# A change to a kernel

A Trainium2 kernel in raw Bass. Each change is traced through the code before it is run; then its result is given, and at the end why.

## The inputs

From the reference program:

~~~python
kernel_name = 'mk_metaformer_d1_conv_nhwc128_r4_08b6ea'
~~~

The reference program's inputs, by name, type and shape:

~~~text
x: float32 [1, 128, 128, 32]
L0_conv_Z_mask_row: float32 [1, 128, 128]
L0_conv_ln1_w: float32 [32]
L0_conv_ln1_b: float32 [32]
L0_conv_lrp_w: float32 [64, 32]
L0_conv_lrp_b: float32 [64]
L0_conv_gate_w: float32 [64, 32]
L0_conv_gate_b: float32 [64]
L0_conv_og_w: float32 [32, 32]
L0_conv_og_b: float32 [32]
L0_conv_ln2_w: float32 [32]
L0_conv_ln2_b: float32 [32]
L0_conv_op_w: float32 [32, 32]
L0_conv_out_bias: float32 [32]
L0_ffn_router_w: float32 [32, 8]
L0_ffn_router_b: float32 [8]
L0_ffn_expert_w: float32 [8, 32, 32]
L0_ffn_expert_b: float32 [8, 32]
~~~

## The kernel

This version passes the check below. Parts that the changes do not touch are left out, as marked.

~~~python
from contextlib import ExitStack
import concourse.bass as bass
from concourse import mybir
P = 128
N = 128
C = 32
E = 8
R = P // C
F1 = 4 * C
G = 8
JG = N // G
W = JG * C
CH = JG // R
PARTS = 3
HG = G // 2
WARM = 9
STAY_WARM = 12
LN_C_EPS = 1e-6
LN_EPS = 1e-5
ALU = mybir.AluOpType
ACT = mybir.ActivationFunctionType
F32 = mybir.dt.float32
BF16 = mybir.dt.bfloat16
I32 = mybir.dt.int32
AX_X = mybir.AxisListType.X
HEAD = [("centre", P), ("z_scale", 1), ("z_bias", 1)]
NORM = [("ident", P), ("slot_mean", C), ("slot_first", P)]
EARLY = [("w1", F1), ("b1", F1), ("ln1_w", 1), ("ln1_b", 1), ("against_first", P), ("first", P)]
LATE = [("mask", N), ("w4", R * 2 * C), ("router", R * E), ("expert", 2 * C), ("expert_b", 2 * C),
        ("ln2_w", 1), ("ln2_b", 1), ("og_b", 1), ("out_b", 1), ("sel", 2 * R * P), ("slot", P),
        ("slot_bias", HG * C)]
CHOICE = [("pairs", P), ("versus", P), ("from_second", 1), ("beats", C), ("parts", PARTS * P)]
def columns(parts):
    at, out = 0, {}
    for name, width in parts:
        out[name] = (at, width)
        at += width
    return out, at
def bass_metaformer(nc, x_F, head, norm, early, late, choice, out):
# ... lines 40 to 44 left out
    with ExitStack() as ctx:
        def sb(name, width, dt=F32):
            return ctx.enter_context(nc.sbuf_tensor(name, [P, width], dt))
        def sem(name):
            return ctx.enter_context(nc.semaphore(name))
        def grid(ap, inner=C):
            return ap.rearrange("p (j c) -> p j c", c=inner)
        ps = ctx.enter_context(nc.psum_tensor("ps", [P, 8, 512], F32))
# ... lines 53 to 67 left out
        nmean, ssum, std = (stats[:, n * N:(n + 1) * N] for n in range(3))
# ... lines 69 to 88 left out
        rootT = [sb(f"rootT{h}", W) for h in range(2)]
        rootF = [sb(f"rootF{h}", W) for h in range(2)]
        stdF = [sb(f"stdF{h}", W) for h in range(2)]
        logitF = [sb(f"logitF{h}", W) for h in range(2)]
        root5 = sb("root5", N)
        warm_root = sb("warm_root", 1)
        def ecp(name):
            a, w = ecol[name]
            return early_sb[:, a:a + w]
        def lcp(name):
            a, w = lcol[name]
            return late_sb[:, a:a + w]
        def ccp(name):
            a, w = ccol[name]
            return choice_sb[:, a:a + w]
        def hcp(name):
            a, w = hcol[name]
            return head_sb[:, a:a + w]
        def ncp(name):
            a, w = ncol[name]
            return norm_sb[:, a:a + w]
        ident = ncp("ident")
        mask = lcp("mask")
        centre = hcp("centre")
        s_head = sem("head_loaded")
# ... lines 114 to 156 left out
        s_rf = sem("tri_root_F_ready")
        s_rb = sem("tri_root_spread")
        s_ts = sem("tri_scaled")
        s_g = sem("out_gate_multiplied")
        s_gs = sem("out_gate_ready")
# ... lines 162 to 192 left out
        s_wb = sem("weights_spread")
        s_wc = sem("spread_weights_copied")
        s_pr = sem("products_ready")
        s_pp = sem("pool_products_ready")
# ... lines 197 to 199 left out
        block = ctx.enter_context(nc.Block())
        def prod(slot, n):
            return (prod1, work)[slot][:, n * W:(n + 1) * W]
        POOL_N = [0, 2, 5]
        VECTOR_N = [n for n in range(2 * R) if n not in POOL_N]
        def expert_half(n):
            return n // R
        def token_of(n):
            return n % R
        def xrep(g, r, groups=1):
            at = r % 2 * HG * W + g % HG * W
            home = (lr[:, 2 * HG * W * (r // 2):2 * HG * W * (r // 2 + 1)] if g < HG else (tri, xk)[r // 2])
            return home[:, at:at + groups * W]
        def weight_part(h, part):
            return parts[h][:, part * W:(part + 1) * W]
        def col(tile, g):
            return tile[:, g * W:(g + 1) * W]
        def square_home(g):
            return col(gates, g % 4)
        def x1_square_home(g):
            homes = (rootT[0][:, :], logitF[1][:, :], w1[:, :], rootF[0][:, :])
            return col(ring, g) if g < HG else homes[g % HG]
        def by_chunk(tile, inner):
            return tile.rearrange("p (q g x) -> p g q x", q=CH, g=HG, x=C)[:, :, :, 0:inner]
        def by_group(tile, inner):
            return tile.rearrange("p (g q x) -> p g q x", g=HG, q=CH, x=inner)
        RING = [("t", 0), ("t", 1), ("g", 0), ("t", 2), ("t", 3), ("g", 1), ("g", 2), ("g", 3), ("root", 0), ("g", 4),
                ("g", 5), ("z", 0), ("z", 1), ("z", 2), ("z", 3), ("var", 0), ("logit", 0), ("root", 1),
                ("p", 0), ("p", 1), ("p", 2), ("p", 3), ("std", 0), ("wins", 0), ("back", 0), ("lead", 0), ("g", 6),
                ("g", 7), ("z", 4), ("z", 5), ("z", 6), ("z", 7), ("w", 0), ("var", 1), ("logit", 1), ("w", 1),
                ("w", 2), ("w", 3), ("std", 1), ("p", 4), ("p", 5), ("p", 6), ("p", 7), ("wins", 1), ("back", 1),
                ("lead", 1), ("y", 0), ("y", 1), ("w", 4), ("w", 5), ("y", 2), ("y", 3), ("w", 6), ("w", 7), ("y", 4),
                ("y", 5), ("y", 6), ("y", 7)]
        HELD = 4
        BY_VECTOR = [1, 3, 6, 7]
        CLOSED_BY_VECTOR = [1, 3, 7]
        X1_COPIED_BY_VECTOR = [1, 3, 5]
        def ring_bank(job):
            return ps[:, RING.index(job) % 4, :]
        def turn_bank(g):
            return ring_bank(("t", g)) if g < HG else ps[:, HELD + g % HG, :]
        def ring_wait(eng, job):
            k = RING.index(job)
            if k < 4:
                return
            kind, n = RING[k - 4]
            if kind == "t":
                if n in BY_VECTOR:
                    eng.wait_ge(s_f4v, BY_VECTOR.index(n) + 1)
                else:
                    eng.wait_ge(s_f4, copied_by_scalar(n))
                return
            if kind == "z":
                x1_copied(eng, n)
                return
            done = {"g": s_gs, "root": s_rf, "var": s_sf, "std": s_r5, "logit": s_lf,
                    "p": s_cmp, "wins": s_rm, "back": s_r2f, "lead": s_gap, "w": s_wf, "y": s_yf}[kind]
            eng.wait_ge(done, n + 1)
        def x1_copied(eng, *groups):
            by_vector = [sum(n <= g for n in X1_COPIED_BY_VECTOR) for g in groups if g in X1_COPIED_BY_VECTOR]
            by_scalar = [sum(n <= g and n not in X1_COPIED_BY_VECTOR for n in range(G))
                         for g in groups if g not in X1_COPIED_BY_VECTOR]
            if by_vector:
                eng.wait_ge(s_zfv, max(by_vector))
            if by_scalar:
                eng.wait_ge(s_zf, max(by_scalar))
        def copied_by_scalar(g):
            return sum(n <= g and n not in BY_VECTOR for n in range(G))
        def triF_ready(eng, g):
            if g in BY_VECTOR:
                eng.wait_ge(s_f4v, BY_VECTOR.index(g) + 1)
            else:
                eng.wait_ge(s_f4, copied_by_scalar(g))
        def wait(eng, semaphore, value):
            if not isinstance(value, int) or value > 0:
                eng.wait_ge(semaphore, value)
        HN = N // 2
        def tri_channels(b):
            v = grid(tri[:, :])[:, :, 4 * b:4 * b + 4].rearrange("p (u q h r) c -> p h u q r c", q=2, h=2, r=2)
            return [v[:, h] for h in range(2)]
        def product_channels(b):
            v = ps[:, b, :].rearrange("p (c u h q r) -> p h u q r c", c=4, h=2, q=2, r=2)
            return [v[:, h] for h in range(2)]
        def unit_bank(u):
            return 2 * (u % 4)
        def unit_out(u):
            b = unit_bank(u)
            return ps[:, b:b + 2, :].rearrange("p b (r f) -> p f (b r)", f=F1)
        def unit_gates(u):
            return grid(gates[:, u % 4 * W:(u % 4 + 1) * W], 8)
        def first_tokens(u):
            return slice(8 * u, 8 * u + 8)
        MASKED_BY_VECTOR = [3, 7, 11, 15]
        VAR_BANK, ROOT_BANK, W1_BANK = 4, 6, 5
        STD_BANK = [5, 7]
        def x_bank(g):
            return 7 if g == G - 1 else g % 4
        def spread_bank(g):
            return g
        @block.sync
        def _(sp):
            sp.dma_start(head_sb[:, :], head).then_inc(s_head, 16)
            for g in range(G):
                sp.dma_start(col(xi, g), col(x_F, g)).then_inc(s_x[g], 16)
                if g == 2:
                    sp.dma_start(norm_sb[:, :], norm).then_inc(s_norm, 16)
                if g == 5:
                    sp.dma_start(early_sb[:, :], early).then_inc(s_early, 16)
            sp.dma_start(late_sb[:, :], late).then_inc(s_late, 16)
            sp.dma_start(choice_sb[:, :], choice).then_inc(s_choice, 16)
            for h in range(2):
                sp.wait_ge(s_sf, h + 1)
                sp.wait_ge(s_l, h + 1)
                x1_copied(sp, *range(HG * h, HG * h + HG))
                for g in range(HG):
                    sp.dma_start(col(triF, HG * h + g)[0:P:C, :],
                                 stdF[h][C * g:C * g + C:E, :]).then_inc(s_xd[h], 16)
                sp.wait_ge(s_xd[h], 16 * HG)
                for p in (2 * h, 2 * h + 1):
                    for r in range(R):
                        to = xrep(2 * p, r, groups=2)
                        for e in range(R):
                            sp.dma_start(to[C * e:C * e + C, :],
                                         triF[C * r:C * r + C, 2 * p * W:(2 * p + 2) * W]).then_inc(s_xr[p][r], 16)
            for g in range(G):
                sp.wait_ge(s_yf, g + 1)
                sp.dma_start(out[:, g * W:(g + 1) * W], col(xi, g)).then_inc(s_out, 16)
            sp.wait_ge(s_out, 16 * G)
        @block.gpsimd
        def _(pool):
# ... lines 330 to 339 left out
            pool.wait_ge(s_late, 16)
            pool.tensor_scalar(w4in[:, :], lcp("w4")[:, P:2 * P], lcp("ln2_w"), None, ALU.mult).then_inc(s_p2, 1)
            def masked(u):
                if u in MASKED_BY_VECTOR:
                    return
                pool.wait_ge(s_gate, u + 1)
                pool.tensor_tensor(unit_gates(u), unit_gates(u),
                                   mask[:, first_tokens(u)].unsqueeze(1).broadcast_to([P, 2 * C, 8]),
                                   ALU.mult).then_inc(s_gm, 1)
            for u in range(2 * G):
                masked(u)
            def centred4(g):
                pool.wait_ge(s_tmean, g // 2 + 1)
                wait(pool, s_tvar, g - 3)
                pool.tensor_tensor(grid(square_home(g)), grid(col(tri, g)),
                                   nmean[:, g * JG:(g + 1) * JG].unsqueeze(2).broadcast_to([P, JG, C]),
                                   ALU.add).then_inc(s_cen, 1)
            def residual(g):
                triF_ready(pool, g)
                pool.wait_ge(s_x[g], 16)
                pool.tensor_tensor(col(xi, g), col(xi, g), col(triF, g), ALU.add).then_inc(s_resp, 1)
            def closed(g):
                pool.wait_ge(s_ug, g + 1)
                pool.wait_ge(s_resp, g + 1)
                pool.tensor_tensor(col(xi, g), col(xi, g), col(xk, g), ALU.add).then_inc(s_x1, 1)
            def root_of_each(h):
                pool.wait_ge(s_r5, h + 1)
                pool.tensor_copy(grid(rootE[:, :], E),
                                 root5[:, h * HN:(h + 1) * HN].unsqueeze(2).broadcast_to([P, HN, E])).then_inc(s_r5e, 1)
# ... lines 369 to 378 left out
            centred4(6)
            closed(0)
            centred4(7)
            closed(2)
            for g in range(4, G):
                residual(g)
            root_of_each(0)
            for g in range(4, G - 1):
                closed(g)
            def product(g, *numbers):
                for n in numbers:
                    a = POOL_N.index(n)
                    if a == 0:
                        wait(pool, s_y, g - 1)
                    pool.wait_ge(s_wc, len(POOL_N) * g + (a + 1))
                    pool.wait_ge(s_xr[g // 2][token_of(n)], 16 * R)
                    pool.tensor_tensor(prod(g % 2, n), wcopy[:, a * W:(a + 1) * W], xrep(g, token_of(n)),
                                       ALU.mult).then_inc(s_pp, 1)
            product(0, *POOL_N)
            root_of_each(1)
            for g in range(1, G):
                product(g, *POOL_N)
        @block.scalar
        def _(act):
            def load_roots():
                act.activation(warm_root[:, :], eps[:, :], ACT.Sqrt)
            def load_gates():
                act.activation(warm_root[:, :], eps[:, :], ACT.Sigmoid)
            def x_square(g):
                act.wait_ge(s_az, g + 1)
                act.activation(col(triF, g), ps[:, x_bank(g), :], ACT.Square).then_inc(s_asq, 1)
            def x_std(h):
                act.wait_ge(s_av, h + 1)
                act.activation(stdF[h][:, :], ps[:, VAR_BANK, :], ACT.Sqrt, bias=eps1[:, :],
                               scale=1.0 + LN_EPS).then_inc(s_as, 1)
            def x_root_copy(h):
                act.wait_ge(s_art, h + 1)
                act.activation(rootF[h][:, :], ps[:, ROOT_BANK, :], ACT.Copy).then_inc(s_arf, 1)
            def gate(u):
                act.wait_ge(s_proj, u + 1)
                act.activation(unit_gates(u), unit_out(u)[:, 0:2 * C, :], ACT.Sigmoid).then_inc(s_gate, 1)
# ... lines 420 to 437 left out
            for b in range(0, 8, 2):
                act.wait_ge(s_tri, b + 1)
                for to, product in zip(tri_channels(b), product_channels(b)):
                    act.activation(to, product, ACT.Copy).then_inc(s_trs, 1)
            def triF_copy(g):
                act.wait_ge(s_t4, g + 1)
                act.activation(col(triF, g), turn_bank(g), ACT.Copy).then_inc(s_f4, 1)
            def square4(g):
                act.wait_ge(s_cen, g + 1)
                act.activation(square_home(g), square_home(g), ACT.Square).then_inc(s_tsq, 1)
            def out_gate(g):
                act.wait_ge(s_g, g + 1)
                act.activation(col(xk, g), ring_bank(("g", g)), ACT.Sigmoid, bias=lcp("og_b")).then_inc(s_gs, 1)
            def tri_std(h):
                act.wait_ge(s_tvar, HG * (h + 1))
                act.activation(std[:, h * HN:(h + 1) * HN], ssum[:, h * HN:(h + 1) * HN], ACT.Sqrt,
                               bias=eps[:, :], scale=1.0 / C).then_inc(s_tstd, 1)
            def root_copy(h):
                act.wait_ge(s_rt, h + 1)
                act.activation(rootF[h][:, :], ring_bank(("root", h)), ACT.Copy).then_inc(s_rf, 1)
            def x1_square(g):
                act.wait_ge(s_z, g + 1)
                act.activation(x1_square_home(g), ring_bank(("z", g)), ACT.Square).then_inc(s_q5, 1)
            def x1_copy(g):
                act.wait_ge(s_z, g + 1)
                act.activation(col(triF, g), ring_bank(("z", g)), ACT.Copy).then_inc(s_zf, 1)
            def x1_std(h):
                act.wait_ge(s_v5, h + 1)
                act.activation(stdF[h][:, :], ring_bank(("var", h)), ACT.Sqrt, bias=eps[:, :]).then_inc(s_sf, 1)
            def logit_copy(h):
                act.wait_ge(s_l, h + 1)
                act.activation(logitF[h][:, :], ring_bank(("logit", h)), ACT.Copy).then_inc(s_lf, 1)
            def root_back_copy(h):
                act.wait_ge(s_r2, h + 1)
                act.activation(root2F[h][:, :], ring_bank(("back", h)), ACT.Copy).then_inc(s_r2f, 1)
            def probabilities(h):
                act.wait_ge(s_gap, h + 1)
                act.activation(weight[h][:, :], weight[h][:, :], ACT.Sigmoid).then_inc(s_sig, 1)
            def round_part(h, part):
                act.wait_ge(s_rem[h], part + 1)
                act.activation(weight_part(h, part), weight[h][:, :], ACT.Copy).then_inc(s_part[h], 1)
            def w3_copy(g):
                act.wait_ge(s_wt, g + 1)
                act.activation(col(w3F, g), ring_bank(("w", g)), ACT.Copy).then_inc(s_wf, 1)
            def weights_copy(g, a):
                act.wait_ge(s_wb, 8 * g + (POOL_N[a] + 1))
                wait(act, s_pp, len(POOL_N) * g + (a + 1 - len(POOL_N)))
                act.activation(wcopy[:, a * W:(a + 1) * W], ps[:, HELD + POOL_N[a] % 4, :], ACT.Copy)\
                   .then_inc(s_wc, 1)
            triF_copy(0)
            square4(0)
            triF_copy(2)
            out_gate(0)
            square4(1)
            out_gate(1)
            square4(2)
            square4(3)
# ... lines 495 to 500 left out
            square4(5)
            out_gate(2)
            out_gate(3)
            out_gate(4)
            square4(6)
            out_gate(5)
            load_roots()
            x1_square(0)
            square4(7)
            x1_square(1)
            x1_copy(0)
            x1_square(2)
            x1_square(3)
            x1_copy(2)
            tri_std(1)
            x1_std(0)
            root_copy(1)
            logit_copy(0)
            load_gates()
            out_gate(6)
            root_back_copy(0)
            probabilities(0)
            out_gate(7)
            load_roots()
            round_part(0, 0)
            x1_square(4)
            round_part(0, 1)
            x1_copy(4)
            x1_square(5)
            round_part(0, 2)
            x1_square(6)
            x1_copy(6)
            w3_copy(0)
            x1_square(7)
            x1_copy(7)
            weights_copy(0, 0)
            weights_copy(0, 1)
            x1_std(1)
            w3_copy(1)
            weights_copy(0, 2)
            logit_copy(1)
            w3_copy(2)
            w3_copy(3)
            weights_copy(1, 0)
            weights_copy(1, 1)
            root_back_copy(1)
            weights_copy(1, 2)
            load_gates()
            probabilities(1)
            weights_copy(2, 0)
            weights_copy(2, 1)
            round_part(1, 0)
            weights_copy(2, 2)
            round_part(1, 1)
            weights_copy(3, 0)
            round_part(1, 2)
            weights_copy(3, 1)
            weights_copy(3, 2)
            w3_copy(4)
            w3_copy(5)
            for g in range(4, G):
                for a in range(len(POOL_N)):
                    weights_copy(g, a)
                if g == 4:
                    w3_copy(6)
                    w3_copy(7)
        @block.tensor
        def _(pe):
            def keep_warm(bank, count):
                for _ in range(count):
                    pe.matmul(ps[:, bank, :], ones_b[:, :], warm[:, :], start=True, stop=True)
            pe.wait_ge(s_ones, 2)
            keep_warm(6, WARM)
            def centre_x(g):
                if g == 0:
                    pe.wait_ge(s_head, 16)
                pe.wait_ge(s_x[g], 16)
                if 4 <= g < G - 1:
                    pe.wait_ge(s_azc, g - 3)
                pe.matmul(ps[:, x_bank(g), :], centre, col(xi, g), start=True, stop=True).then_inc(s_az, 1)
            def x_variance(h):
                if h == 0:
                    pe.wait_ge(s_norm, 16)
                else:
                    pe.wait_ge(s_as, 1)
                pe.wait_ge(s_asq, HG * (h + 1))
                for g in range(HG):
                    m = pe.matmul(ps[C * g:C * g + C, VAR_BANK, :], ncp("slot_mean"), col(triF, HG * h + g),
                                  start=True, stop=True)
                m.then_inc(s_av, 1)
            def x_turn_std(h):
                pe.wait_ge(s_as, h + 1)
                wait(pe, s_azc, G * h)
                for q in range(CH):
                    t = pe.transpose(ps[:, STD_BANK[h], q * P:(q + 1) * P], stdF[h][:, q * P:(q + 1) * P], ident)
                t.then_inc(s_ast, 1)
            def x_turn_root(h):
                pe.wait_ge(s_arp, h + 1)
                wait(pe, s_arf, h)
                for q in range(CH):
                    t = pe.transpose(ps[:, ROOT_BANK, q * P:(q + 1) * P], rootT[h][:, q * P:(q + 1) * P], ident)
                t.then_inc(s_art, 1)
            def x_spread(h):
                pe.wait_ge(s_arf, h + 1)
                if h == 0:
                    pe.wait_ge(s_azc, G - 1)
                else:
                    pe.wait_ge(s_w1, R)
                for g in range(HG):
                    rows = slice(C * g, C * g + C)
                    pe.matmul(ps[:, spread_bank(HG * h + g), :], ncp("slot_first")[rows, :], rootF[h][rows, :],
                              start=True, stop=True).then_inc(s_arb, 1)
            def first_weights():
                pe.wait_ge(s_lnb, 2)
                pe.wait_ge(s_arp, 1)
                pe.matmul(ps[:, W1_BANK, 0:F1], ecp("against_first"), w1in[:, :], start=True, stop=False)
                pe.matmul(ps[:, W1_BANK, 0:F1], lnb[:, :], ecp("w1"), start=False, stop=True).then_inc(s_brow, 1)
            def project(u):
                if u < 4:
# ... lines 620 to 623 left out
                for q in range(2):
                    at = g * W + (2 * p + q) * P
                    for b in range(2):
                        rows = slice(P // 2 * b, P // 2 * (b + 1))
                        m = pe.matmul(ps[:, unit_bank(u) + b, 2 * F1 * q:2 * F1 * (q + 1)], xk[rows, at:at + P],
                                      w1[rows, 2 * F1 * b:2 * F1 * (b + 1)], start=True, stop=True)
                m.then_inc(s_proj, 1)
            for g in range(5):
# ... lines 632 to 652 left out
            for to, left, right in ((ps[:, 3, 0:P], centre, w4in[:, :]),
                                    (ps[:, 3, P:P + 1], lcp("w4")[:, P:2 * P], lcp("ln2_b")),
                                    (ps[:, 2, 0:2 * C], ecp("against_first"), lcp("expert"))):
                pe.matmul(to, left, right, start=True, stop=True).then_inc(s_brow, 1)
            keep_warm(0, 4)
            pe.wait_ge(s_lr, 2 * G)
            for c in range(C):
                if c == 8:
                    pe.wait_ge(s_w4, 1)
                m = pe.matmul(ps[:, c // 4, (c % 4) * N:(c % 4 + 1) * N], lr[:, (C + c) * N:(C + c + 1) * N],
                              lr[:, c * N:(c + 1) * N], start=True, stop=True)
                if c % 4 == 3:
                    m.then_inc(s_tri, 1)
            def turn_tri(g):
                if g < HG:
                    ring_wait(pe, ("t", g))
                for q in range(CH):
                    t = pe.transpose(turn_bank(g)[:, q * P:(q + 1) * P],
                                     tri[:, g * W + q * P:g * W + (q + 1) * P], ident)
                t.then_inc(s_t4, 1)
            def out_gate(g):
                triF_ready(pe, g)
                ring_wait(pe, ("g", g))
                pe.matmul(ring_bank(("g", g)), lcp("w4")[:, 0:P], col(triF, g), start=True, stop=True).then_inc(s_g, 1)
            def turn_root(h):
                pe.wait_ge(s_rpad, h + 1)
                ring_wait(pe, ("root", h))
                for q in range(CH):
                    t = pe.transpose(ring_bank(("root", h))[:, q * P:(q + 1) * P], rootT[h][:, q * P:(q + 1) * P],
                                     ident)
                t.then_inc(s_rt, 1)
            def slot_rows(g):
                return slice(C * g, C * g + C)
            def spread_root(h):
                pe.wait_ge(s_rf, h + 1)
                if h == 0:
                    triF_ready(pe, HG + 1)
                    triF_ready(pe, G - 1)
                else:
                    pe.wait_ge(s_ug, HG)
                for g in range(HG):
                    m = pe.matmul(ps[:, HELD + g, :], lcp("slot")[slot_rows(g), :], rootF[h][slot_rows(g), :],
                                  start=True, stop=True)
                m.then_inc(s_rb, 1)
            def update(g):
                pe.wait_ge(s_ts, g + 1)
                pe.matmul(ps[:, HELD + g % HG, :], w4U[:, :], col(tri, g), start=True, stop=True).then_inc(s_u, 1)
            def centre_x1(g):
                if g in CLOSED_BY_VECTOR:
                    pe.wait_ge(s_x1v, CLOSED_BY_VECTOR.index(g) + 1)
                else:
                    pe.wait_ge(s_x1, sum(n <= g and n not in CLOSED_BY_VECTOR for n in range(G)))
                ring_wait(pe, ("z", g))
                pe.matmul(ring_bank(("z", g)), centre, col(xi, g), start=True, stop=True).then_inc(s_z, 1)
            def variance(h):
                pe.wait_ge(s_q5, HG * (h + 1))
                ring_wait(pe, ("var", h))
                for g in range(HG):
                    m = pe.matmul(ring_bank(("var", h))[slot_rows(g), :], ncp("slot_mean"), x1_square_home(HG * h + g),
                                  start=True, stop=True)
                m.then_inc(s_v5, 1)
            def turn_std(h):
                ring_wait(pe, ("std", h))
                for q in range(CH):
                    t = pe.transpose(ring_bank(("std", h))[:, q * P:(q + 1) * P], stdF[h][:, q * P:(q + 1) * P], ident)
                t.then_inc(s_st, 1)
            def logits(h):
                x1_copied(pe, *range(HG * h, HG * h + HG))
                ring_wait(pe, ("logit", h))
                for g in range(HG):
                    pe.matmul(ring_bank(("logit", h))[slot_rows(g), :], lcp("router"), col(triF, HG * h + g),
                              start=True, stop=False)
            def logit_bias(h):
                pe.wait_ge(s_sf, h + 1)
                for g in range(HG):
                    m = pe.matmul(ring_bank(("logit", h))[slot_rows(g), :], lcp("slot_bias")[:, C * g:C * g + C],
                                  stdF[h][:, :], start=False, stop=True)
                m.then_inc(s_l, 1)
            def pair_differences(h):
                pe.wait_ge(s_lf, h + 1)
                for g in range(HG):
                    ring_wait(pe, ("p", HG * h + g))
                    pe.matmul(ring_bank(("p", HG * h + g)), ccp("pairs")[slot_rows(g), :], logitF[h][slot_rows(g), :],
                              start=True, stop=True).then_inc(s_d, 1)
            def wins(h):
                ring_wait(pe, ("wins", h))
                pe.wait_ge(s_w4, 2)
                for g in range(HG):
                    pe.wait_ge(s_cmp, HG * h + g + 1)
                    m = pe.matmul(ring_bank(("wins", h))[slot_rows(g), :], beats_b[:, 0:C], col(won, g),
                                  start=True, stop=True)
                m.then_inc(s_cnt, 1)
            def turn_root_back(h):
                pe.wait_ge(s_r5e, h + 1)
                ring_wait(pe, ("back", h))
                for q in range(CH):
                    t = pe.transpose(ring_bank(("back", h))[:, q * P:(q + 1) * P], rootE[:, q * P:(q + 1) * P], ident)
                t.then_inc(s_r2, 1)
            def lead(h):
                pe.wait_ge(s_top, h + 1)
                ring_wait(pe, ("lead", h))
                pe.matmul(ring_bank(("lead", h)), ccp("versus"), weight[h][:, :], start=True, stop=True)\
                    .then_inc(s_q, 1)
            def turn_weights(*groups):
                pe.wait_ge(s_part[groups[0] // HG], PARTS)
                for g in groups:
                    ring_wait(pe, ("w", g))
                for part in range(PARTS):
                    at = C + part * P
                    for g in groups:
                        m = pe.matmul(ring_bank(("w", g)), beats_b[slot_rows(g % HG), at:at + P],
                                      weight_part(g // HG, part)[slot_rows(g % HG), :],
                                      start=(part == 0), stop=(part == PARTS - 1))
                        if part == PARTS - 1:
                            m.then_inc(s_wt, 1)
# ... lines 768 to 770 left out
            turn_tri(1)
            out_gate(0)
            turn_tri(2)
            turn_tri(3)
            out_gate(1)
            for g in range(4, G):
                turn_tri(g)
            out_gate(2)
            out_gate(3)
            ring_wait(pe, ("root", 0))
            keep_warm(RING.index(("root", 0)) % 4, 6)
            turn_root(0)
            out_gate(4)
            spread_root(0)
            pe.wait_ge(s_w4, 2)
            update(0)
            update(1)
            out_gate(5)
            update(2)
            update(3)
            for g in range(4):
                centre_x1(g)
            variance(0)
            logits(0)
            turn_root(1)
            logit_bias(0)
            spread_root(1)
            pair_differences(0)
            update(4)
            update(5)
            turn_std(0)
            wins(0)
            out_gate(6)
            turn_root_back(0)
            lead(0)
            update(6)
            update(7)
            out_gate(7)
            def used_before(numbers, n):
                if n >= 4:
                    return sum(m <= n - 4 for m in numbers)
                return sum(m <= n + 4 for m in numbers) - len(numbers)
            def spread(g, *numbers):
                for n in numbers:
                    if (n + 4) % 8 in POOL_N:
                        wait(pe, s_wc, len(POOL_N) * g + used_before(POOL_N, n))
                    else:
                        wait(pe, s_pr, len(VECTOR_N) * g + used_before(VECTOR_N, n))
                    pe.matmul(ps[:, HELD + n % 4, :], selb[slot_rows(n % R), n * P:(n + 1) * P],
                              col(w3F, g)[slot_rows(n % R), :], start=True, stop=True).then_inc(s_wb, 1)
            def sum_experts(g, h):
                if h == 0:
                    ring_wait(pe, ("y", g))
                pe.wait_ge(s_pr, len(VECTOR_N) * g + sum(n < R * (h + 1) for n in VECTOR_N))
                pe.wait_ge(s_pp, len(POOL_N) * g + sum(n < R * (h + 1) for n in POOL_N))
                for r in range(R):
                    m = pe.matmul(ring_bank(("y", g))[C * r:C * r + C, :], wexp[:, h * C:(h + 1) * C],
                                  prod(g % 2, R * h + r), start=(h == 0), stop=(h == 1))
                if h == 1:
                    m.then_inc(s_y, 1)
            def spread_first(g):
                pe.wait_ge(s_wf, g + 1)
                spread(g, 0, 1)
            ring_wait(pe, ("z", 4))
            keep_warm(RING.index(("z", 4)) % 4, 4)
            centre_x1(4)
            for g in (5, 6):
                ring_wait(pe, ("z", g))
                keep_warm(RING.index(("z", g)) % 4, 3)
                centre_x1(g)
            turn_weights(0)
            centre_x1(7)
            spread_first(0)
            spread(0, 2, 3)
            variance(1)
            logits(1)
            spread(0, 4, 5, 6, 7)
            logit_bias(1)
            turn_weights(1, 2, 3)
            turn_std(1)
            spread_first(1)
            spread(1, 2, 3)
            pair_differences(1)
            spread(1, 4, 5, 6, 7)
            turn_root_back(1)
            wins(1)
            sum_experts(0, 0)
            lead(1)
            sum_experts(0, 1)
            for g in range(2, G):
                spread_first(g)
                spread(g, 2, 3)
                if g == 3:
                    turn_weights(4, 5)
                sum_experts(g - 1, 0)
                spread(g, 4, 5, 6, 7)
                sum_experts(g - 1, 1)
                if g == 4:
                    turn_weights(6, 7)
            sum_experts(G - 1, 0)
            sum_experts(G - 1, 1)
        @block.vector
        def _(dve):
            def z_copied(g):
                if g == 0:
                    dve.wait_ge(s_head, 16)
                dve.wait_ge(s_asq, g + 1)
                dve.tensor_scalar(col(xk, g), ps[:, x_bank(g), :], hcp("z_scale"), hcp("z_bias"), ALU.mult,
                                  ALU.add).then_inc(s_azc, 1)
            def x_root(h):
                dve.wait_ge(s_clear, 4)
                dve.wait_ge(s_ast, h + 1)
                dve.reciprocal(by_chunk(rootT[h][:, :], R),
                               by_chunk(ps[:, STD_BANK[h], :], C)[:, :, :, 0:C:E]).then_inc(s_arp, 1)
            def normalised(g):
                dve.wait_ge(s_arb, g + 1)
                dve.wait_ge(s_azc, g + 1)
                dve.tensor_tensor(col(xk, g), ps[:, spread_bank(g), :], col(xk, g), ALU.mult).then_inc(s_xn, 1)
            def linear_masked(u):
                dve.wait_ge(s_gate, u + 1)
                dve.tensor_tensor(unit_out(u)[:, 2 * C:4 * C, :], unit_out(u)[:, 2 * C:4 * C, :],
                                  mask[:, first_tokens(u)].unsqueeze(1).broadcast_to([P, 2 * C, 8]),
                                  ALU.mult).then_inc(s_lm, 1)
            def gated(u):
                if u in MASKED_BY_VECTOR:
                    dve.wait_ge(s_lm, MASKED_BY_VECTOR.index(u) + 1)
                else:
                    dve.wait_ge(s_gm, u + 1 - sum(n <= u for n in MASKED_BY_VECTOR))
                dve.tensor_tensor(grid(lr[:, :], N)[:, :, first_tokens(u)], unit_out(u)[:, 2 * C:4 * C, :],
                                  unit_gates(u), ALU.mult).then_inc(s_lr, 1)
# ... lines 901 to 922 left out
            dve.wait_ge(s_brow, 4)
            dve.tensor_tensor(wexp[:, :], ps[:, 2, 0:2 * C], lcp("expert_b"), ALU.add)
            dve.tensor_tensor(cb[:, :], ps[:, 3, P:P + 1], lcp("out_b"), ALU.add)
            dve.tensor_copy(w4U[:, :], ps[:, 3, 0:P]).then_inc(s_w4, 1)
            dve.tensor_copy(selb[:, :], lcp("sel"))
            dve.wait_ge(s_choice, 16)
            at = ccol["beats"][0]
            dve.tensor_copy(beats_b[:, :], choice_sb[:, at:at + C + PARTS * P]).then_inc(s_w4, 1)
            for b in range(1, 8, 2):
                dve.wait_ge(s_tri, b + 1)
                for to, product in zip(tri_channels(b), product_channels(b)):
                    dve.tensor_copy(to, product).then_inc(s_trd, 1)
            def half_of(stat, n):
                return stat[:, n * HN:(n + 1) * HN]
            def tri_sum(g):
                dve.tensor_reduce(ssum[:, g * JG:(g + 1) * JG], grid(col(tri, g)), AX_X, ALU.add).then_inc(s_tsum, 1)
            def tri_mean(p):
                dve.wait_ge(s_tsum, 2 * p + 2)
                at = slice(2 * p * JG, (2 * p + 2) * JG)
                dve.tensor_scalar(nmean[:, at], ssum[:, at], -1.0 / C, None, ALU.mult).then_inc(s_tmean, 1)
            def triF_copy(g):
                dve.wait_ge(s_t4, g + 1)
                dve.tensor_copy(col(triF, g), turn_bank(g)).then_inc(s_f4v, 1)
            def tri_squares(g):
                dve.wait_ge(s_tsq, g + 1)
                dve.tensor_reduce(ssum[:, g * JG:(g + 1) * JG], grid(square_home(g)), AX_X, ALU.add)\
                   .then_inc(s_tvar, 1)
            def tri_root(h):
                dve.wait_ge(s_clear, 4)
                dve.wait_ge(s_tstd, h + 1)
                dve.reciprocal(by_chunk(rootT[h][:, :], R), by_group(half_of(std, h), R)).then_inc(s_rpad, 1)
            def tri_scaled(g):
                dve.wait_ge(s_rb, g // HG + 1)
                triF_ready(dve, g)
                dve.tensor_tensor(col(tri, g), ps[:, HELD + g % HG, :], col(triF, g), ALU.mult).then_inc(s_ts, 1)
            def gated_update(g):
                dve.wait_ge(s_u, g + 1)
                dve.wait_ge(s_gs, g + 1)
                dve.scalar_tensor_tensor(out=col(xk, g), in0=ps[:, HELD + g % HG, :], scalar=cb[:, 0:1],
                                         in1=col(xk, g), op0=ALU.add, op1=ALU.mult).then_inc(s_ug, 1)
            def closed(g):
                dve.wait_ge(s_ug, g + 1)
                dve.wait_ge(s_resp, g + 1)
                dve.tensor_tensor(col(xi, g), col(xi, g), col(xk, g), ALU.add).then_inc(s_x1v, 1)
            def x1_copy(g):
                dve.wait_ge(s_q5, g + 1)
                dve.tensor_copy(col(triF, g), ring_bank(("z", g))).then_inc(s_zfv, 1)
            def x1_root(h):
                dve.wait_ge(s_st, h + 1)
                dve.reciprocal(half_of(root5, h), ring_bank(("std", h))[:, 0:W:E]).then_inc(s_r5, 1)
            dve.wait_ge(s_trs, 8)
            dve.wait_ge(s_trd, 8)
# ... lines 975 to 981 left out
            triF_copy(3)
            tri_squares(0)
            tri_squares(1)
            tri_sum(4)
            tri_squares(2)
            tri_sum(5)
            tri_squares(3)
            tri_mean(2)
            tri_root(0)
            triF_copy(6)
            triF_copy(7)
            tri_sum(6)
            tri_sum(7)
            tri_mean(3)
            tri_scaled(0)
            tri_scaled(1)
            tri_scaled(2)
            gated_update(0)
            tri_scaled(3)
            gated_update(1)
            closed(1)
            gated_update(2)
            gated_update(3)
            closed(3)
            tri_squares(4)
            tri_squares(5)
            x1_copy(1)
            tri_squares(6)
            tri_squares(7)
            x1_copy(3)
            tri_root(1)
            def compared(n):
                dve.wait_ge(s_d, n + 1)
                dve.tensor_scalar(col(won, n % HG), ring_bank(("p", n)), 0.0, None, ALU.is_ge).then_inc(s_cmp, 1)
            def of_top_two(h, values, to):
                return dve.scalar_tensor_tensor(out=to, in0=ring_bank(("wins", h)), scalar=ccp("from_second"),
                                                in1=values, op0=ALU.is_ge, op1=ALU.mult)
            def top_two(h):
                dve.wait_ge(s_cnt, h + 1)
                of_top_two(h, logitF[h][:, :], weight[h][:, :]).then_inc(s_top, 1)
            def lead_scaled(h):
                dve.wait_ge(s_q, h + 1)
                dve.wait_ge(s_r2f, h + 1)
                dve.tensor_tensor(weight[h][:, :], ring_bank(("lead", h)), root2F[h][:, :], ALU.mult)\
                   .then_inc(s_gap, 1)
            def top_two_roots(h):
                of_top_two(h, root2F[h][:, :], root2F[h][:, :]).then_inc(s_rm, 1)
            def weigh(h):
                dve.wait_ge(s_sig, h + 1)
                dve.wait_ge(s_rm, h + 1)
                dve.tensor_tensor(weight[h][:, :], weight[h][:, :], root2F[h][:, :], ALU.mult).then_inc(s_rem[h], 1)
            def remainder(h, part):
                dve.wait_ge(s_part[h], part + 1)
                dve.tensor_tensor(weight[h][:, :], weight[h][:, :], weight_part(h, part), ALU.subtract)\
                   .then_inc(s_rem[h], 1)
            def product(g, *numbers):
                for n in numbers:
                    if n == VECTOR_N[0]:
                        wait(dve, s_y, g - 1)
                    dve.wait_ge(s_xr[g // 2][token_of(n)], 16 * R)
                    dve.wait_ge(s_wb, 8 * g + (n + 1))
                    dve.tensor_tensor(prod(g % 2, n), ps[:, HELD + n % 4, :], xrep(g, token_of(n)),
                                      ALU.mult).then_inc(s_pr, 1)
            def add_x1(g):
                dve.wait_ge(s_y, g + 1)
                dve.tensor_tensor(col(xi, g), ring_bank(("y", g)), col(xi, g), ALU.add).then_inc(s_yf, 1)
            tri_scaled(4)
            tri_scaled(5)
            for n in range(HG):
                compared(n)
            x1_root(0)
            tri_scaled(6)
            top_two(0)
            tri_scaled(7)
            gated_update(4)
            lead_scaled(0)
            top_two_roots(0)
            gated_update(5)
            weigh(0)
            gated_update(6)
            remainder(0, 0)
            gated_update(7)
            remainder(0, 1)
            closed(7)
            x1_copy(5)
            product(0, *VECTOR_N)
            product(1, *VECTOR_N[0:2])
            x1_root(1)
            for n in range(HG, G):
                compared(n)
            product(1, VECTOR_N[2])
            top_two(1)
            product(1, *VECTOR_N[3:5])
            lead_scaled(1)
            top_two_roots(1)
            add_x1(0)
            weigh(1)
            product(2, *VECTOR_N[0:2])
            remainder(1, 0)
            product(2, *VECTOR_N[2:4])
            remainder(1, 1)
            product(2, VECTOR_N[4])
            add_x1(1)
            product(3, *VECTOR_N)
            add_x1(2)
            for g in range(4, G):
                product(g, *VECTOR_N)
                add_x1(g - 1)
            add_x1(G - 1)
_OUT = ((1, N, N, C), "float32")
def kernel(**inputs):
    import numpy as _np
    import concourse.bacc as _bacc
    from concourse import mybir as _mybir
    from concourse.bass_utils import run_bass_kernel_spmd as _run
    a = {k.replace("L0_conv_", "").replace("L0_ffn_", ""): _np.asarray(v) for k, v in inputs.items()}
    f32 = a["x"].dtype
    def blocks(m):
        out = _np.zeros((R, m.shape[0], R, m.shape[1]), f32)
        for r in range(R):
            out[r, :, r, :] = m
        return out.reshape(R * m.shape[0], R * m.shape[1])
    def rows(v, times=1):
        return _np.tile(v, times)[None, :].repeat(P, axis=0)
    def column(v):
        return _np.tile(v, R)[:, None]
# ... lines 1108 to 1113 left out
    sel = sel.reshape(P, 2 * R * P)
    slot = _np.zeros((R, C, R, C), f32)
    slot_mean = _np.zeros((R, C, C), f32)
    for r in range(R):
        slot[:, r, r, :] = 1.0
        slot_mean[r, :, E * r:E * r + E] = 1.0 / C
    slot, slot_mean = slot.reshape(P, P), slot_mean.reshape(P, C)
    slot_bias = _np.zeros((R, C, R, R, E), f32)
    for g in range(R):
# ... lines 1123 to 1144 left out
    from_second = _np.tile(E - 2.0 - _np.arange(E), R * R).astype(f32)[:, None]
# ... lines 1146 to 1148 left out
    head_row = (_np.arange(P) % C == 0).astype(f32)[:, None]
    slot_first = slot.copy().reshape(R, C, R, C)
    slot_first[:, :, :, 0] = 0.0
    slot_first[:, R, :, 0] = 1.0
# ... lines 1153 to 1155 left out
    fields = {
        "centre": centre, "z_scale": 1.0 - head_row, "z_bias": head_row,
        "ident": ident, "slot_mean": slot_mean, "slot_first": slot_first.reshape(P, P),
        "w1": _np.tile(w1, (R, 1)), "b1": _np.tile(b1, (R, 1)), "ln1_w": column(a["ln1_w"]), "ln1_b": column(a["ln1_b"]),
# ... lines 1160 to 1167 left out
        "og_b": column(a["og_b"]), "out_b": column(a["out_bias"]),
        "slot_bias": slot_bias, "sel": sel, "slot": slot,
        "pairs": pairs.reshape(P, P), "versus": versus.reshape(P, P), "from_second": from_second,
        "beats": beats.reshape(P, C), "parts": to_parts.reshape(P, PARTS * P),
    }
    def packed(parts):
        return _np.ascontiguousarray(_np.concatenate([fields[n] for n, _ in parts], axis=1))
# ... lines 1175 to 1180 left out
    args = [nc.dram_tensor(n, v.shape, _mybir.dt.from_np(v.dtype), kind="ExternalInput").ap()
            for n, v in arrays.items()]
    out = nc.dram_tensor("out_0", (N, N * C), _mybir.dt.from_np(_np.dtype(_OUT[1])), kind="ExternalOutput").ap()
# ... lines 1184 to 1189 left out
~~~

## The check

Each version is built for the chip and then run in the instruction-level simulator with its race detector on. The run must end, and the outputs must be finite and agree with the reference within bounds. A version can fail by a data race, a semaphore race, a deadlock, NaN or inf, wrong values, a read of memory that it has not written, or a refusal by the build. The simulator fills memory that was never written with NaN and refuses most reads of bytes that still belong to an earlier tile. The race detector takes semaphore waits and drains, with what follows from them, as order. Queue order serves between TensorE's matmuls and transposes, except in the row-tile case below; on another engine it does not order a compute instruction's write after an earlier compute instruction's read, whatever the distance. It also counts as data races, when nothing orders them, two engines on one PSUM bank and 32-partition quadrant, reads included; two matmuls from different row tiles of one tiling mode into one bank and quadrant; and two Pool instructions in which different Q7 cores both read or both write the same 16 partitions, the cores being counted from each operand's start partition. A wait on an engine's compute instruction covers its earlier compute instructions. Most reads of SBUF or PSUM bytes last written under another tensor's name are refused, padding included.

## Change 1, to the kernel above

~~~diff
--- before.py
+++ after.py
@@ -226,14 +226,14 @@
         RING = [("t", 0), ("t", 1), ("g", 0), ("t", 2), ("t", 3), ("g", 1), ("g", 2), ("g", 3), ("root", 0), ("g", 4),
                 ("g", 5), ("z", 0), ("z", 1), ("z", 2), ("z", 3), ("var", 0), ("logit", 0), ("root", 1),
                 ("p", 0), ("p", 1), ("p", 2), ("p", 3), ("std", 0), ("wins", 0), ("back", 0), ("lead", 0), ("g", 6),
-                ("g", 7), ("z", 4), ("z", 5), ("z", 6), ("z", 7), ("w", 0), ("var", 1), ("logit", 1), ("w", 1),
-                ("w", 2), ("w", 3), ("std", 1), ("p", 4), ("p", 5), ("p", 6), ("p", 7), ("wins", 1), ("back", 1),
-                ("lead", 1), ("y", 0), ("y", 1), ("w", 4), ("w", 5), ("y", 2), ("y", 3), ("w", 6), ("w", 7), ("y", 4),
+                ("z", 4), ("g", 7), ("z", 5), ("z", 6), ("z", 7), ("w", 0), ("w", 1), ("w", 2), ("w", 3), ("var", 1),
+                ("logit", 1), ("std", 1), ("y", 0), ("p", 4), ("p", 5), ("p", 6), ("p", 7), ("wins", 1), ("back", 1),
+                ("lead", 1), ("y", 1), ("w", 4), ("w", 5), ("y", 2), ("y", 3), ("w", 6), ("w", 7), ("y", 4),
                 ("y", 5), ("y", 6), ("y", 7)]
         HELD = 4
         BY_VECTOR = [1, 3, 6, 7]
         CLOSED_BY_VECTOR = [1, 3, 7]
-        X1_COPIED_BY_VECTOR = [1, 3, 5]
+        X1_COPIED_BY_VECTOR = [1, 3, 5, 7]
         def ring_bank(job):
             return ps[:, RING.index(job) % 4, :]
         def turn_bank(g):
@@ -395,8 +395,10 @@
                     pool.tensor_tensor(prod(g % 2, n), wcopy[:, a * W:(a + 1) * W], xrep(g, token_of(n)),
                                        ALU.mult).then_inc(s_pp, 1)
             product(0, *POOL_N)
+            product(1, *POOL_N[0:2])
             root_of_each(1)
-            for g in range(1, G):
+            product(1, *POOL_N[2:3])
+            for g in range(2, G):
                 product(g, *POOL_N)
         @block.scalar
         def _(act):
@@ -521,33 +523,32 @@
             root_back_copy(0)
             probabilities(0)
             out_gate(7)
+            round_part(0, 0)
             load_roots()
-            round_part(0, 0)
             x1_square(4)
             round_part(0, 1)
             x1_copy(4)
             x1_square(5)
             round_part(0, 2)
             x1_square(6)
+            w3_copy(0)
             x1_copy(6)
-            w3_copy(0)
             x1_square(7)
-            x1_copy(7)
             weights_copy(0, 0)
+            w3_copy(1)
             weights_copy(0, 1)
             x1_std(1)
-            w3_copy(1)
             weights_copy(0, 2)
             logit_copy(1)
             w3_copy(2)
+            weights_copy(1, 0)
             w3_copy(3)
-            weights_copy(1, 0)
             weights_copy(1, 1)
+            weights_copy(1, 2)
+            weights_copy(2, 0)
             root_back_copy(1)
-            weights_copy(1, 2)
             load_gates()
             probabilities(1)
-            weights_copy(2, 0)
             weights_copy(2, 1)
             round_part(1, 0)
             weights_copy(2, 2)
@@ -691,9 +692,8 @@
                 else:
                     pe.wait_ge(s_ug, HG)
                 for g in range(HG):
-                    m = pe.matmul(ps[:, HELD + g, :], lcp("slot")[slot_rows(g), :], rootF[h][slot_rows(g), :],
-                                  start=True, stop=True)
-                m.then_inc(s_rb, 1)
+                    pe.matmul(ps[:, HELD + g, :], lcp("slot")[slot_rows(g), :], rootF[h][slot_rows(g), :],
+                              start=True, stop=True).then_inc(s_rb, 1)
             def update(g):
                 pe.wait_ge(s_ts, g + 1)
                 pe.matmul(ps[:, HELD + g % HG, :], w4U[:, :], col(tri, g), start=True, stop=True).then_inc(s_u, 1)
@@ -791,10 +791,10 @@
             for g in range(4):
                 centre_x1(g)
             variance(0)
+            turn_root(1)
             logits(0)
-            turn_root(1)
+            spread_root(1)
             logit_bias(0)
-            spread_root(1)
             pair_differences(0)
             update(4)
             update(5)
@@ -803,9 +803,9 @@
             out_gate(6)
             turn_root_back(0)
             lead(0)
+            out_gate(7)
             update(6)
             update(7)
-            out_gate(7)
             def used_before(numbers, n):
                 if n >= 4:
                     return sum(m <= n - 4 for m in numbers)
@@ -842,22 +842,30 @@
             centre_x1(7)
             spread_first(0)
             spread(0, 2, 3)
+            turn_weights(1, 2)
             variance(1)
+            spread(0, 4, 5, 6, 7)
             logits(1)
-            spread(0, 4, 5, 6, 7)
             logit_bias(1)
-            turn_weights(1, 2, 3)
-            turn_std(1)
             spread_first(1)
             spread(1, 2, 3)
+            turn_std(1)
+            turn_weights(3)
+            spread(1, 4, 5, 6, 7)
+            sum_experts(0, 0)
+            sum_experts(0, 1)
             pair_differences(1)
-            spread(1, 4, 5, 6, 7)
+            spread_first(2)
+            spread(2, 2, 3)
             turn_root_back(1)
             wins(1)
-            sum_experts(0, 0)
+            sum_experts(1, 0)
             lead(1)
-            sum_experts(0, 1)
-            for g in range(2, G):
+            spread(2, 4, 5, 6, 7)
+            sum_experts(1, 1)
+            for g in range(3, G):
+                spread_first(g)
+                spread(g, 2, 3)
                 spread_first(g)
                 spread(g, 2, 3)
                 if g == 3:
@@ -952,7 +960,7 @@
                 dve.wait_ge(s_tstd, h + 1)
                 dve.reciprocal(by_chunk(rootT[h][:, :], R), by_group(half_of(std, h), R)).then_inc(s_rpad, 1)
             def tri_scaled(g):
-                dve.wait_ge(s_rb, g // HG + 1)
+                dve.wait_ge(s_rb, g + 1)
                 triF_ready(dve, g)
                 dve.tensor_tensor(col(tri, g), ps[:, HELD + g % HG, :], col(triF, g), ALU.mult).then_inc(s_ts, 1)
             def gated_update(g):
@@ -1003,13 +1011,11 @@
             gated_update(2)
             gated_update(3)
             closed(3)
-            tri_squares(4)
-            tri_squares(5)
+            for g in range(4, G):
+                tri_squares(g)
             x1_copy(1)
-            tri_squares(6)
-            tri_squares(7)
+            tri_root(1)
             x1_copy(3)
-            tri_root(1)
             def compared(n):
                 dve.wait_ge(s_d, n + 1)
                 dve.tensor_scalar(col(won, n % HG), ring_bank(("p", n)), 0.0, None, ALU.is_ge).then_inc(s_cmp, 1)
@@ -1045,44 +1051,44 @@
             def add_x1(g):
                 dve.wait_ge(s_y, g + 1)
                 dve.tensor_tensor(col(xi, g), ring_bank(("y", g)), col(xi, g), ALU.add).then_inc(s_yf, 1)
-            tri_scaled(4)
-            tri_scaled(5)
+            for g in range(4, G):
+                tri_scaled(g)
             for n in range(HG):
                 compared(n)
             x1_root(0)
-            tri_scaled(6)
+            gated_update(4)
             top_two(0)
-            tri_scaled(7)
-            gated_update(4)
+            gated_update(5)
             lead_scaled(0)
             top_two_roots(0)
-            gated_update(5)
+            gated_update(6)
             weigh(0)
-            gated_update(6)
+            gated_update(7)
             remainder(0, 0)
-            gated_update(7)
+            closed(7)
             remainder(0, 1)
-            closed(7)
             x1_copy(5)
-            product(0, *VECTOR_N)
-            product(1, *VECTOR_N[0:2])
+            product(0, VECTOR_N[0])
+            x1_copy(7)
+            product(0, *VECTOR_N[1:5])
+            product(1, *VECTOR_N)
             x1_root(1)
+            add_x1(0)
             for n in range(HG, G):
                 compared(n)
-            product(1, VECTOR_N[2])
             top_two(1)
-            product(1, *VECTOR_N[3:5])
+            product(2, *VECTOR_N[0:2])
             lead_scaled(1)
             top_two_roots(1)
-            add_x1(0)
+            product(2, VECTOR_N[2])
             weigh(1)
-            product(2, *VECTOR_N[0:2])
+            add_x1(1)
+            product(2, VECTOR_N[3])
             remainder(1, 0)
-            product(2, *VECTOR_N[2:4])
+            product(2, VECTOR_N[4])
+            product(3, VECTOR_N[0])
             remainder(1, 1)
-            product(2, VECTOR_N[4])
-            add_x1(1)
-            product(3, *VECTOR_N)
+            product(3, *VECTOR_N[1:5])
             add_x1(2)
             for g in range(4, G):
                 product(g, *VECTOR_N)
~~~

### Trace

1. The diff, hunk by hunk.
- RING: z4 moves before g7, the w0..w3 block before var1, and y0 before p4; it still feeds PSUM banks 0–3. X1_COPIED_BY_VECTOR gains 7 (s_zfv against s_zf).
- Pool: product(1, 0) and product(1, 2) move before root_of_each(1), product(1, 5) after it.
- Scalar: round_part(0,0) goes before load_roots, the w3_copy and weights_copy order shifts, and x1_copy(7) is removed.
- spread_root: one s_rb increment per g, banks 4–7.
- Tensor prologue: turn_root(1) before logits(0), spread_root(1) before logit_bias(0), out_gate(7) before update(6).
- Tensor tail: turn_weights(1,2), turn_weights(3), sum_experts(0), the group-2 spreads and sum_experts(1) are unrolled; the loop starts at 3 and its body has two more lines.
- Vector: tri_scaled waits s_rb >= g + 1; tri_squares, tri_root(1), gated_update, x1_copy(7), product and add_x1 are reordered.

2. RING indices. z4 is 27, g7 28, z5 29, z6 30, z7 31, w0..w3 32–35, var1 36, logit1 37, std1 38, y0 39, p4..p7 40–43, wins1 44, back1 45, lead1 46, y1 47. The last is y7 at 57. Does each job wait on the correct previous holder of its bank? ring_wait reads RING[k-4]: z4 waits wins0 (s_rm >= 1), z5 waits lead0 (s_gap >= 1), w3 waits z7, y0 waits w3 (s_wf >= 4), p7 waits y0 (s_yf >= 1), y1 waits p7 (s_cmp >= 8). The holder is computed from the list, so the order is kept; only cycles remain to be tested.

3. x1_copy(7) on Vector. For z7, x1_copied gives s_zfv >= 4. Vector issues x1_copy(1), (3), (5), (7) in that order, so the fourth increment is group 7. The copy waits s_q5 >= 8, which also covers Scalar's square read of the same bank. Scalar's count for group 6 is 0, 2, 4, 6, so 4, matching its four copies. Consistent.

4. spread_root and tri_scaled. s_rb now reaches 4 after h=0 and 8 after h=1, one per bank; tri_scaled(g) waits g+1, which is its own matmul into bank 4+g%4. spread_root(1) waits s_ug >= 4, so the gated_update(0..3) reads of banks 4–7 are over. update(4) waits s_ts >= 5, after tri_scaled(4) read bank 4. No exposed access.

5. Do the moves up to group 2 make a cycle? turn_root(1) (17) needs z2 copied and s_rpad >= 2; Vector's tri_root(1) needs tri_std(1) on Scalar, which follows x1_copy(2) and needs s_tvar >= 8, all ahead of any need for root1. out_gate(7) (28) waits back0's s_r2f; root_back_copy(0) follows Scalar's out_gate(6), already issued by PE. gated_update(6) then gets update(6) and s_gs 7. probabilities(0) needs lead_scaled(0), which precedes gated_update(6). That chain ends.

6. Tail to group 2. turn_weights(0) needs three round parts; these need weigh and remainder, ahead of x1_copy(5). centre_x1(7) needs closed(7), before remainder(0,1). logits(1) needs x1_copy(7), which follows product(0,1), whose spread PE issued earlier. p6 waits std1, s_r5 >= 2: x1_root(1) comes after product(1,*), whose spreads 4–7 precede pair_differences(1). p7 needs add_x1(0), after sum_experts(0,1), already issued. spread(2,6) waits s_wc >= 8: weights_copy(2,1) lies behind probabilities(1), hence lead_scaled(1), hence lead(1), issued before spread(2,4). weights_copy(2,0) waits s_pp >= 4, and product(1,0) on Pool is no longer behind root_of_each(1). Nothing locks.

7. The loop from 3. The diff adds two lines and keeps the same two as context:
```
for g in range(3, G):
    spread_first(g)
    spread(g, 2, 3)
    spread_first(g)
    spread(g, 2, 3)
```
So spreads 0, 1, 2, 3 are issued twice in each group from 3 on. Is the second set guarded by anything? For g=3, n=0: (0+4)%8 = 4 is not in POOL_N = [0, 2, 5], so the wait is s_pr >= 15 + used_before. VECTOR_N = [1, 3, 4, 6, 7]; values <= 4 number 3, less 5 is -2, giving 13. For n=1: 5 is in POOL_N, so s_wc >= 9 + 3 - 3 = 9. For n=2: s_pr >= 14. For n=3: s_pr >= 15. The repeats have exactly these values, already met by the first set, and spread_first's s_wf >= 4 too. None of them names a reader of the first set's group-3 data.

8. Readers of the first set. After group 2, s_wb is 24. First spread(3,0) makes it 25, spread(3,1) 26. Scalar's weights_copy(3,0) waits s_wb >= 8*3+1 = 25, then reads `ps[:, HELD + 0, :]`, bank 4. Vector's product(3,1) waits s_wb >= 26 and reads bank 5. The repeated spread(3,0), which takes s_wb to 29, writes bank 4 with `start=True` over all 128 partitions; the repeated spread(3,1) writes bank 5.

9. Could an indirect wait order repeat against reader? The repeat of n=0 would need s_wc >= 10 (weights_copy(3,0) is the tenth), but the greatest s_wc PE has waited for is 9. The repeat of n=1 would need s_pr >= 16 (product(3,1) is the sixteenth), and PE has waited only for 15. The readers wait for counts met by the first set, so they are not placed after the repeats either. Nothing orders them: a TensorE write against Scalar and Vector reads on one bank and all quadrants. The Trainium skill states that hardware does not arbitrate such an access and raises PSUM_COLLISION; the check counts it as a data race.

10. Further effect of the repeats. s_wb stands at 28 after the first four and 32 after the repeats, so product(3,4), waiting s_wb >= 29, is met by the repeated spread(3,0), before spread(3,4) is issued. It can then read bank 4 with the weights of n=0: wrong products as well, later. Group 4 waits 33 while the counter drifts by four per group. All s_wb increments come from PE in program order, so this is over-counting on one queue, not two producers racing to meet one wait. No wait becomes unreachable, so no hang follows from it.

11. Remaining places. round_part(0,0) before load_roots touches parts, weight and warm_root only. prod(1, n) writes by Pool before root_of_each(1) still wait s_wc and s_xr. Body lines of project and the early stages are partly left out and are not touched.

12. Weighing. The earliest fault is at group 3: unguarded repeated matmuls into banks 4 and 5 while Scalar and Vector may read them, unordered on every schedule. The wrong values from the early s_wb release come behind it. The forecast is a data race on PSUM.

Verdict before the run: it fails with a data race (chance of passing: 2 in 100).

### Result

The version failed with a data race.

~~~text
PsumBankConflict: PSUM bank conflict (core 0): PE WRITE(ps) and the earlier Activation READ(ps) both use PSUM bank 4, partitions 0-31, and nothing orders them: the earlier instruction is Activation instruction #108 and engine PE is only synchronized with Activation instructions through #106.
Prior Instruction I-559 : ACT Activation wait:S[pool_products_ready]>=7 out=[dt.float32@wcopy_set:[[1536, 128], [1, 512]]] in=[dt.float32@ps_set+2048:[[4096, 128], [1, 512]], 0, 1, 0] func=ActivationFunctionType.Copy  update:S[spread_weights_copied]++1
Current Instruction I-1172 :  PE Matmult wait:S[products_ready]>=13 out=[dt.float32@ps_set+2048:[[4096, 128], [1, 512]]] in=[dt.bfloat16@w3F_set+1536:[[4096, 32], [1, 512]], dt.bfloat16@selb_set:[[1024, 32], [1, 128]]] start_tensor_calc=True stop_tensor_calc=True tile_size=(32, 128) tile_position=(0, 0)  update:S[weights_spread]++1
~~~

## Trying a fix

Steps 7 to 9 found it: I-559 is `weights_copy(3,0)`, whose `s_pp` wait is 7; I-1172 is the repeated `spread(3,0)`, whose `s_pr` wait is 13. Activation #106 is `weights_copy(2,2)`, the ninth `s_wc` increment. The repeated pair must go.

~~~diff
--- before.py
+++ after.py
@@ -867,6 +867,4 @@
                 spread_first(g)
                 spread(g, 2, 3)
-                spread_first(g)
-                spread(g, 2, 3)
                 if g == 3:
                     turn_weights(4, 5)
~~~

Each group from 3 on again issues eight spreads, so `s_wb` grows by 8 per group and every rewrite of banks 4 to 7 waits for the previous reader through `s_wc` or `s_pr`. The patch adds no wait. A fault hidden later in the reordered tail, or an alias of `work` in left-out lines, is the remaining risk; the printed ring and semaphore chains close, so it weighs little. Chance of passing: 90 in 100.

The patched version passed the check.

The run confirms that dropping the repeated pair ends the reported conflict and that the check finds no second fault behind it; the patched version was not run on a chip. The patch cures the fault: it adds no wait, and gives up no overlap and no reordering that the change set out to make. No other printed loop repeats a `spread` call. The reorderings passed together, so none is proven alone.

## Why change 1 failed

The deciding rule is in the check: two engines on one PSUM bank and 32-partition quadrant need order between them. Before the change each `spread(g, n)` was issued once, so from group 3 on its `s_wc` or `s_pr` wait counted the bank's previous reader.

A run on a chip could go wrong (none was made). Where the write and the read overlap in time, the Trainium skill (PSUM — Partial Sum Buffer) says that the hardware raises PSUM_COLLISION and that colliding readers mostly get wrong data.

The trace in hindsight. The forecast was right, and by the real cause: the deciding steps 7 to 9 hold, and recounting their waits and the RING indices gives the same values.

Step 11 is false where it says "touches parts, weight and warm_root only"; `load_roots` also reads `eps`.

The bank 5 race with `product(3,1)` from step 8 follows from the code, but the message names only bank 4. Step 10's early release of `product(3,4)` was not seen in a run either; the patched version lacks it, since group 3 then posts eight increments. The pass of the patched version supports the reorderings checked in steps 2 to 6. Step 11 names `project` as partly left out; nothing decisive rested on it.

To carry over. When a loop over groups is partly unrolled, check that each producer call appears as often as the counts in the waits assume: a repeated call may pass waits already met, can then overwrite a bank that a reader still uses unless something else orders it after that reader, and over-counts the ready semaphore.
